# A change to a kernel

A Trainium2 kernel in raw Bass. Each change is traced through the code before it is run; then its result is given, and at the end why.

## The inputs

From the reference program:

~~~python
kernel_name = 'mk_conv_seq_d4_conv_nhwc512_r4_fe2bd6'
~~~

The reference program's inputs, by name, type and shape:

~~~text
x: float32 [8, 16, 16, 128]
L0_conv_Wq: float32 [128, 16]
L0_conv_bq: float32 [16]
L0_conv_Wk: float32 [128, 16]
L0_conv_bk: float32 [16]
L0_conv_Wv: float32 [128, 128]
L0_conv_bv: float32 [128]
L0_conv_gamma: float32 [1]
L1_conv_w1: float32 [2, 8, 16, 16]
L1_conv_b1: float32 [2, 8, 16]
L1_conv_w2: float32 [2, 8, 16, 16]
L1_conv_b2: float32 [2, 8, 16]
L2_conv_Wq: float32 [128, 16]
L2_conv_bq: float32 [16]
L2_conv_Wk: float32 [128, 16]
L2_conv_bk: float32 [16]
L2_conv_Wv: float32 [128, 128]
L2_conv_bv: float32 [128]
L2_conv_gamma: float32 [1]
L3_conv_gn_gamma: float32 [128]
L3_conv_gn_beta: float32 [128]
L3_conv_wq: float32 [128, 128]
L3_conv_bq: float32 [128]
L3_conv_wk: float32 [128, 128]
L3_conv_bk: float32 [128]
L3_conv_wv: float32 [128, 128]
L3_conv_bv: float32 [128]
L3_conv_wo: float32 [128, 128]
L3_conv_bo: float32 [128]
~~~

## The kernel

This version passes the check below. Parts that the changes do not touch are left out, as marked.

~~~python
from collections import namedtuple
from contextlib import ExitStack
import numpy as np
import concourse.bass as bass
from concourse import mybir
BATCH, HEIGHT, WIDTH, C = 8, 16, 16, 128
TOKENS = HEIGHT * WIDTH
TILE = 128
TILES = TOKENS // TILE
LAYERS = 4
MIXER, NORMED = 1, 3
CQ = C // 8
CV = C + 1
BLOCKS, BS = 8, 16
GROUPS = 32
MEMBERS = C // GROUPS
SHRINK = 0.01
WARM_UP = [TOKENS, TOKENS, TILE]
EPS = 1e-6
SCALE3 = 1.0 / float(np.sqrt(np.float32(C)))
FMAX = 3.0e38
ROWS = [[0, 8, 1, 2, 3, 13, 14, 15], [4, 5, 6, 7, 9, 10, 11, 12]]
XT_LOADS = [(0, 1), (1, 2), (2, 4), (4, BATCH)]
X_LOADS = [(0, 2), (2, BATCH)]
FIXED = 4
HALF = (TILE // 2 + FIXED // 2, TILE // 2)
SUMS = sum(HALF)
FREQ = 2 * SUMS
def frequency_orders():
    pairs, backward = [], []
    for rows in ROWS:
        fixed, first, second = [], [], []
        for h in rows:
            for v in range(WIDTH):
                partner = (-h % HEIGHT, -v % WIDTH)
                if partner == (h, v):
                    fixed.append((h, v))
                elif partner not in first:
                    first.append((h, v))
                    second.append(partner)
# ... lines 41 to 46 left out
def shape_constants():
    def cas(a, n):
        t = 2.0 * np.pi * ((a % n) / n)
        return np.cos(t) + np.sin(t)
# ... lines 51 to 56 left out
        def table(order):
            return np.array([[cas(w * v, WIDTH) if h == g else 0.0 for g, v in order]
                             for h, w in tokens])
# ... lines 60 to 64 left out
    places = np.tile(np.eye(size), (GROUPS, 1))
# ... lines 66 to 70 left out
CONSTANTS = ["cas", "forward", "backward", "mask", "group_ones"]
CONSTANT_WIDTHS = [C, FREQ, TILES * TILE, C, C]
Job = namedtuple("Job", "layer image")
JOBS = [Job(layer, image) for layer in range(LAYERS) for image in range(BATCH)]
JOBS.insert(NORMED * BATCH, None)
SLOTS = len(JOBS) + 1
LAST = JOBS[-1]
def job_at(slot, back):
    return JOBS[slot - back] if 0 <= slot - back < len(JOBS) else None
def attends(job):
    return job is not None and job.layer != MIXER
def mixes(job):
    return job is not None and job.layer == MIXER
def scales(job):
    return attends(job) and job.layer > MIXER
def is_plain(job):
    return attends(job) and job.layer != NORMED
def by_age(now, plain, normed):
    if is_plain(job_at(now, plain)):
        return job_at(now, plain)
    last = job_at(now, normed)
    return last if last is not None and last.layer == NORMED else None
WHOLE, BY_HALVES = (slice(0, C),), (slice(0, C // 2), slice(C // 2, C))
def array_columns(slot):
    between = mixes(job_at(slot, 2)) and by_age(slot, 4, 3) is None
    return BY_HALVES if between else WHOLE
def shared(image):
    return image >= BATCH // 2
def made_by_others(image):
    alone = sum(not shared(i) for i in range(image + 1))
    return image + 1 + alone, image + 1 - alone
TURNS = [9, 10, 13, 16]
def plain_pair(job):
    return is_plain(job) and job.image % PAIR == 0
def nth(job):
    before = job.layer - (job.layer > MIXER)
    return (0 if mixes(job) else before * BATCH) + job.image + 1
PREPARED = {5: ["mixer0", "mixer1"], 7: ["mixer2", "mixer3"], 19: ["weights3", "values3"],
            21: ["bias3"]}
PAIR = 2
def completed_pair(job):
    if job is None or job.layer != NORMED - 1 or job.image % PAIR != PAIR - 1:
        return None
    return job.image // PAIR
HC = C // 2
HC = C // 2
GROUP = 32
GROUPED = C // GROUP
COLUMNS = ["b1k", "b1n", "b2k", "b2n", "gn_gamma", "gn_beta", "bq3", "bv3",
           "gamma0", "gamma2", "bq0", "bk0", "bq2", "bk2"]
EARLY = 2 * GROUP + len(COLUMNS) + MEMBERS
def prepared_until(slot):
    return sum(len(names) for now, names in PREPARED.items() if now <= slot)
def build(nc, x_rows_d, early_d, ident_d, constants_d, values0_d, values_d,
          blocks_d, layer3_d, out):
    fp32 = mybir.dt.float32
    ALU = mybir.AluOpType
    ACT = mybir.ActivationFunctionType
    ctx = ExitStack()
    with ctx:
        def sb(name, shape):
            return ctx.enter_context(nc.sbuf_tensor(name, shape, fp32))
        def sem(name):
            return ctx.enter_context(nc.semaphore(name))
# ... lines 135 to 192 left out
        banks = ctx.enter_context(nc.psum_tensor("banks", [128, 8, 512], fp32))
        def half(job):
            return job.image % 2
        QUARTER_BANKS = [0, 1, 6, 7]
        def energy_bank(job):
            return banks[:, half(job), :]
        def energy_quarter(job, group):
            at = half(job) * TILE
            return banks[:, QUARTER_BANKS[group], at:at + TILE]
        def energy_pair(job, tile):
            at, column_at = QUARTER_BANKS[2 * tile], half(job) * TILE
            return banks[:, at:at + 2, column_at:column_at + TILE]
# ... lines 205 to 209 left out
        def prepared_strip(k):
            return banks[:, 2, k * TOKENS:k * TOKENS + C + 3]
        def group_bank(pair):
            return banks[:, 3 if pair < 2 else 6, 0:PAIR * 2 * MEMBERS * 3]
        def g_bank(job):
            return banks[:, 7 if job.image == 0 else 4, 0:TOKENS]
        def y_bank(job):
            return banks[:, half(job), 0:TOKENS]
        def result_bank(job):
            return banks[:, 4 if job.image >= BATCH - PAIR else 6 + half(job), 0:TOKENS]
        def turned_bank(k):
            return banks[:, 6 + k if k < 2 else 5, :]
        next_to_last_turned_bank, next_to_last_mixed_bank = banks[:, 6, :], banks[:, 3, 0:TOKENS]
        def last_turned_bank(tile):
            return banks[:, 5 if tile else 7, 0:TOKENS].rearrange("p (m t) -> p m t", m=TILES)
        def last_mixed_bank(tile):
            return banks[:, 0 if tile else 2, 0:TILE]
# ... lines 227 to 269 left out
        def channels_first(job):
            if job.layer == 0:
                return xt_in[:, job.image, :]
            if job.layer == NORMED:
                return normed[:, job.image % 4, :]
            return stream[:, job.image, :]
        def wait_channels_first(engine, job):
            if job.layer == 0:
                engine.wait_ge(xt_loaded[[e > job.image for _, e in XT_LOADS].index(True)], 16)
            elif job.layer == NORMED:
                engine.wait_ge(normed_ready, job.image + 1)
            else:
                engine.wait_ge(layer_done[MIXER], job.image + 1)
        def strided(t, start, step, length):
            at = t[:, start:start + 1]
            return bass.AP(at.tensor, at.offset, [list(at.ap[0]), [step, 2], [1, length]])
        def flat(t):
            return t.rearrange("p t k -> p (t k)")
        def halves(columns):
            return columns.rearrange("p (a b) -> p a b", a=2)
        block = ctx.enter_context(nc.Block())
        def load_xt(engine, k):
            begin, end = (EARLY * (i > 0) + i * TOKENS for i in XT_LOADS[k])
            engine.dma_start(early[:, begin:end], early_d[:, begin:end]).then_inc(
                xt_loaded[k], 16)
        def load_x(engine, k):
            begin, end = X_LOADS[k]
            at = TILES * C
            engine.dma_start(rows[:, begin:end].rearrange("p b t c -> p (b t c)"),
                             x_rows_d[:, begin * at:end * at]).then_inc(x_loaded[k], 16)
        def store(engine, i, at, tokens):
            engine.dma_start(out[:, i, at:at + tokens],
                             stream[:, i, at:at + tokens]).then_inc(stored, 16)
        @block.sync
        def _(sp):
            for k in range(len(XT_LOADS)):
                load_xt(sp, k)
            sp.dma_start(blocks[:, :, :, :], blocks_d).then_inc(blocks_loaded, 16)
            sp.dma_start(constants[:, :], constants_d).then_inc(constants_loaded, 16)
            for i in range(BATCH - 1):
                sp.wait_ge(layer_done[NORMED], i + 1)
                store(sp, i, 0, TOKENS)
            sp.wait_ge(last_done, 1)
            store(sp, BATCH - 1, 0, TILE)
            sp.wait_ge(stored, (BATCH + 1) * 16)
        @block.gpsimd
        def _(pool):
            def attention_rows():
                pool.wait_ge(xt_loaded[0], 16)
                for row, name in ((bq3_rows, "bq3"), (bv3_rows, "bv3")):
                    pool.tensor_copy(row[:, :], column[name].to_broadcast([C, C])).then_inc(
                        rows3_ready, 1)
# ... lines 322 to 344 left out
            def scale_probs(job):
                at = job.image % 4
                for tile in range(TILES):
                    pool.wait_ge(inverse_ready, (nth(job) - 1) * TILES + tile + 1)
                    pool.tensor_tensor(probs[:, half(job), tile, :], probs[:, half(job), tile, :],
                                       inverse[:, at, tile:tile + 1].to_broadcast([TILE, TOKENS]),
                                       ALU.mult).then_inc(scaled_ready, 1)
# ... lines 352 to 369 left out
            def activate_other(job):
                i = job.image
                pool.wait_ge(first_ready, i + 1)
                if i >= 2:
                    pool.wait_ge(y_psum, i - 1)
                for side in range(1 if shared(i) else 2):
                    own = slice(side * HC, (side + 1) * HC)
                    pool.tensor_scalar(
                        halves(hidden[HC:C, half(job), side]),
                        strided(first[own, half(job)], SUMS, -SUMS, SUMS),
                        column["b1n"][own], 0.0, ALU.add, ALU.max).then_inc(other_act_ready, 1)
            def normalize(job):
                i = job.image
                pool.wait_ge(scale_steps, (i // PAIR + 1) * 4)
                if i >= 4:
                    pool.wait_ge(energy_psum, nth(job) - 4)
                pool.tensor_scalar(normed[:, i % 4, :], stream[:, i, :], gn_scale[:, i:i + 1],
                                   gn_shift[:, i:i + 1], ALU.mult, ALU.add).then_inc(
                                       normed_ready, 1)
            def slot(now):
                this, ahead, weighed = job_at(now, 0), job_at(now, -1), by_age(now, 2, 1)
                scale_pair = completed_pair(job_at(now, 6))
                if ahead is not None and ahead.layer == NORMED:
                    normalize(ahead)
                if scale_pair is not None:
                    norm_scales(scale_pair)
                if scales(weighed) and weighed != LAST:
                    scale_probs(weighed)
                if mixes(this):
                    activate_other(this)
            pool.memset(minus_half[:, :], -0.5).then_inc(pool_constants, 1)
# ... lines 401 to 406 left out
        def _(pe):
            def product(parts, out_rows, weights, moving):
                for own in parts:
                    mm = nc.tensor.matmul(out_rows[own], weights[:, own], moving, start=True,
                                          stop=True)
                return mm
            def small_products(b, wq_t, bk_wk_t, bq, bq_rows):
                bk, wk_t = bk_wk_t[:, 0:1], bk_wk_t[:, 1:C + 1]
                nc.tensor.matmul(b[:, 0:C + 1], wq_t, bk_wk_t, start=True, stop=True)
                nc.tensor.matmul(b[:, C + 1:C + 2], wk_t, bq, start=True, stop=True)
                return nc.tensor.matmul(b[:, C + 2:C + 3], bq_rows, bk, start=True, stop=True)
# ... lines 418 to 445 left out
            def project_u(job):
                wait_channels_first(pe, job)
                pe.wait_ge(u_ready, nth(job) - 1)
                if job.image == 0:
                    pe.wait_ge(weights_ready[NORMED], 1)
                nc.tensor.matmul(u_bank, uw[:, 0:C], channels_first(job), start=True,
                                 stop=True).then_inc(u_psum, 1)
            def project_pair(job, now):
                if prepared_until(now):
                    pe.wait_ge(strip_taken, prepared_until(now))
                if job == Job(MIXER + 1, 0):
                    pe.wait_ge(values_loaded, 16)
                    pe.wait_ge(z_ready, BATCH)
                elif job.image > 0:
                    pe.wait_ge(u_ready, nth(job) - 1)
                for i in range(PAIR):
                    wait_channels_first(pe, Job(job.layer, job.image + i))
                    source = channels_first(Job(job.layer, job.image + i))
                    for which in range(2):
                        weights = (plain2 if job.layer else plain0)[:, which * GROUP:][:, 0:GROUP]
# ... lines 466 to 473 left out
            def project_v(job):
                if job.image == 0:
                    pe.wait_ge(group_ready, 2)
                    pe.wait_ge(weights_ready[NORMED], 5)
                pe.wait_ge(v_ready, nth(job) - 1)
                for tile in range(TILES):
                    mm = nc.tensor.matmul(value_bank[:, tile * CV:(tile + 1) * CV],
                                          channels_first(job)[:, tile * TILE:(tile + 1) * TILE],
                                          vw[NORMED][:, :], start=True, stop=True)
                mm.then_inc(v_psum, 1)
            def values_of_pair(job):
                if job.image == 0:
                    pe.wait_ge(weights_ready[job.layer], 1)
                if job == Job(MIXER + 1, 0):
                    pe.wait_ge(first_ready, BATCH)
                elif job.image > 0:
                    pe.wait_ge(v_ready, nth(job) - 1)
                if job == Job(NORMED - 1, BATCH - PAIR):
                    pe.wait_ge(group_ready, 1)
                for i in range(PAIR):
                    source = channels_first(Job(job.layer, job.image + i))
                    for tile in range(TILES):
                        mm = nc.tensor.matmul(plain_value_bank[:, i, tile],
                                              source[:, tile * TILE:(tile + 1) * TILE],
                                              vw[job.layer][:, 0:C], start=True, stop=True)
                mm.then_inc(v_psum, PAIR)
            def energies(job):
                pe.wait_ge(u_ready, nth(job))
                if job.image == 0:
                    pe.wait_ge(negated_ready, (nth(job) - 1) * TILES)
                for tile in range(TILES):
                    mm = nc.tensor.matmul(
                        energy_bank(job)[:, tile * TOKENS:(tile + 1) * TOKENS],
                        u[:, half(job), tile, :], channels_first(job), start=True, stop=True)
                mm.then_inc(energy_psum, 1)
            def energies_of_pair(job):
                pe.wait_ge(u_ready, nth(job) + PAIR - 1)
                if job == Job(MIXER + 1, 0):
                    pe.wait_ge(layer_done[MIXER], BATCH - PAIR)
                    pe.wait_ge(y_ready, BATCH)
                elif job.image > 0:
                    pe.wait_ge(negated_ready, (nth(job) - 1) * TILES)
                at = job.image // PAIR % 2
                for i in range(PAIR):
                    for group in range(GROUPED):
                        own = slice(group * GROUP, group * GROUP + CQ)
                        mm = nc.tensor.matmul(
                            energy_quarter(Job(job.layer, job.image + i), group),
                            qk[own, at, 0, i], qk[own, at, 1, i], start=True, stop=True)
                mm.then_inc(energy_psum, PAIR)
            def transpose_probs(job):
                if job == JOBS[0]:
                    pe.wait_ge(ident_loaded, 16)
                if nth(job) > 1:
                    pe.wait_ge(probs_t_ready, nth(job) - 1)
                if job == Job(MIXER + 1, 0):
                    pe.wait_ge(turned_ready, BATCH // PAIR)
                ready = scaled_ready if scales(job) else probs_ready
                before = (nth(job) - 1 - (BATCH if scales(job) else 0)) * TILES
                for tile in range(TILES):
                    pe.wait_ge(ready, before + tile + 1)
                    for m in range(TILES):
                        at = m * TOKENS + tile * TILE
                        mm = nc.tensor.transpose(
                            probs_t_bank[:, at:at + TILE],
                            probs[:, half(job), tile, m * TILE:(m + 1) * TILE], ident)
                mm.then_inc(probs_t_psum, 1)
            def mix_values(job):
                pe.wait_ge(probs_t_ready, nth(job))
                pe.wait_ge(v_ready, nth(job))
                n, i = job
                if i > 0:
                    pe.wait_ge(layer_done[n], i)
                elif n == NORMED:
                    pe.wait_ge(layer_done[n - 1], BATCH)
                elif n == MIXER + 1:
                    pe.wait_ge(layer_done[MIXER], BATCH)
                values_of = v[:, i]
                if n == 0:
                    for tile in range(TILES):
                        for m in range(TILES):
                            mm = nc.tensor.matmul(
                                mixed_bank[:, tile * C:(tile + 1) * C],
                                probs_t[:, half(job), m, tile * TILE:(tile + 1) * TILE],
                                values_of[:, m, 0:C], start=(m == 0), stop=(m == TILES - 1))
                else:
                    for m in range(TILES):
                        mm = nc.tensor.matmul(mixed_bank, values_of[:, m, 0:C],
                                              probs_t[:, half(job), m, :],
                                              start=(m == 0), stop=(m == TILES - 1))
                mm.then_inc(mixed_psum, 1)
            def transpose_last(tile):
                if tile > 0:
                    pe.wait_ge(probs_t_ready, nth(LAST) - 2)
                pe.wait_ge(last_scaled, tile + 1)
                for m in range(TILES):
                    mm = nc.tensor.transpose(
                        last_turned_bank(tile)[:, m],
                        probs[:, half(LAST), tile, m * TILE:(m + 1) * TILE], ident)
                mm.then_inc(last_turned_psum, 1)
            def transpose_next_to_last():
                job = JOBS[-2]
                pe.wait_ge(turned_ready, BATCH // PAIR)
                pe.wait_ge(group_ready, BATCH // PAIR)
                pe.wait_ge(scaled_ready, (nth(job) - BATCH) * TILES)
                for tile in range(TILES):
                    for m in range(TILES):
                        at = m * TOKENS + tile * TILE
                        mm = nc.tensor.transpose(
                            next_to_last_turned_bank[:, at:at + TILE],
                            probs[:, half(job), tile, m * TILE:(m + 1) * TILE], ident)
                mm.then_inc(probs_t_psum, 1)
            def mix_next_to_last():
                job = JOBS[-2]
                pe.wait_ge(next_to_last_copied, 1)
                pe.wait_ge(v_ready, nth(LAST))
                for m in range(TILES):
                    mm = nc.tensor.matmul(next_to_last_mixed_bank, v[:, job.image, m, 0:C],
                                          probs_t[:, half(job), m, :],
                                          start=(m == 0), stop=(m == TILES - 1))
                mm.then_inc(next_to_last_mixed, 1)
            def mix_last(tile):
                pe.wait_ge(last_turned_ready, tile + 1)
                pe.wait_ge(u_ready, nth(LAST))
                pe.wait_ge(v_ready, nth(LAST))
                for m in range(TILES):
                    mm = nc.tensor.matmul(
                        last_mixed_bank(tile), v[:, LAST.image, m, 0:C],
                        probs_t[:, half(LAST), m, tile * TILE:(tile + 1) * TILE],
                        start=(m == 0), stop=(m == TILES - 1))
                mm.then_inc(last_mixed, 1)
            def forward_tokens(job, parts):
                i = job.image
                pe.wait_ge(layer_done[0], i + 1)
                if i == 0:
                    pe.wait_ge(constants_loaded, 16)
                    pe.wait_ge(u_ready, BATCH)
                    pe.wait_ge(strip_taken, prepared_until(BATCH))
                sums_and_differences = halves(z_bank)
                at = 0
                for tile in range(TILES):
                    pairs = HALF[tile]
                    mm = product(parts, sums_and_differences[:, :, at:at + pairs],
                                 rows[:, i, tile, :],
                                 halves(views["forward"][:, 2 * at:2 * (at + pairs)]))
                    at += pairs
                mm.then_inc(z_psum, 1)
            def first_product(job, parts):
                i = job.image
                pe.wait_ge(z_ready, i + 1)
                if i == 0:
                    pe.wait_ge(mixer_ready, 2)
                    pe.wait_ge(v_ready, BATCH)
                else:
                    pe.wait_ge(first_ready, i)
                b = w_bank
                product(parts, b[:, 0:SUMS], mixer[:, 0], z[:, half(job), 0:SUMS])
                product(parts, b[:, SUMS:FREQ], mixer[:, 1],
                        z[:, half(job), SUMS:FREQ]).then_inc(w_psum, 1)
            def second_product(job):
                i = job.image
                pe.wait_ge(act_ready, (i + 1) * 2)
                by_pool, by_act = made_by_others(i)
                pe.wait_ge(other_act_ready, by_pool)
                if by_act > 0:
                    pe.wait_ge(last_act_ready, by_act)
                if i == 0:
                    pe.wait_ge(mixer_ready, 6)
                if i < 2:
                    pe.wait_ge(negated_ready, BATCH * TILES)
                else:
                    pe.wait_ge(y_ready, i - 1)
                skip = FIXED // 2
                for tile, (at, step) in enumerate(((0, SUMS + skip), (HALF[0], SUMS))):
                    for side in range(2):
                        o = y_bank(job)[side * HC:(side + 1) * HC, tile * TILE:(tile + 1) * TILE]
                        mm = nc.tensor.matmul(
                            halves(o), second[:, side],
                            strided(hidden[:, half(job), side], at, step, TILE // 2),
                            start=True, stop=True)
                mm.then_inc(y_psum, 1)
            def backward_channels(job, parts):
                i = job.image
                pe.wait_ge(y_ready, i + 1)
                if i == 0:
                    pe.wait_ge(turned_ready, 2)
                elif i == 1:
                    pe.wait_ge(layer_done[0], BATCH)
                else:
                    pe.wait_ge(g_ready, i)
                if i == BATCH - 1:
                    pe.wait_ge(layer_done[MIXER], i)
                for tile in range(TILES):
                    mm = product(parts, g_bank(job)[:, tile * C:(tile + 1) * C],
                                 y[:, half(job), tile * TILE:(tile + 1) * TILE], views["cas"])
                mm.then_inc(g_psum, 1)
            def turn(k):
                pe.wait_ge(layer_done[0], (k + 1) * PAIR)
                if k < 2:
                    pe.wait_ge(negated_ready, BATCH * TILES)
                elif k == 2:
                    pe.wait_ge(probs_t_ready, BATCH)
                else:
                    pe.wait_ge(turned_ready, k)
                for i in range(PAIR):
                    for tile in range(TILES):
                        at = i * TOKENS + tile * TILE
                        mm = nc.tensor.transpose(turned_bank(k)[:, at:at + TILE],
                                                 rows[:, k * PAIR + i, tile, :], ident)
                mm.then_inc(turned_psum, 1)
            def backward_tokens(job, parts):
                i = job.image
                pe.wait_ge(g_ready, i + 1)
                if i < 2:
                    pe.wait_ge(turned_ready, i + 1)
                else:
                    pe.wait_ge(layer_done[MIXER], i - 1)
                for tile in range(TILES):
                    mm = product(parts, result_bank(job)[:, tile * TILE:(tile + 1) * TILE],
                                 g[:, half(job), tile, :],
                                 views["backward"][:, tile * TILE:(tile + 1) * TILE])
                mm.then_inc(back_psum, 1)
            def share_stats(pair):
                pe.wait_ge(placed_ready, pair + 1)
                if pair < 2:
                    pe.wait_ge(v_ready, (BATCH + BATCH - PAIR) + pair * PAIR)
                elif pair > 2:
                    pe.wait_ge(group_ready, pair)
                nc.tensor.matmul(group_bank(pair), views["group_ones"],
                                 placed[:, pair].rearrange("p c m s -> p (c m s)"),
                                 start=True, stop=True).then_inc(group_psum, 1)
            def slot(now):
                this, back1, back2, back3 = (job_at(now, k) for k in range(4))
                parts = array_columns(now)
                shared_pair = completed_pair(job_at(now, 5))
                last_mixes = back3 == Job(MIXER, BATCH - 1)
                if plain_pair(back2) and not last_mixes:
                    energies_of_pair(back2)
                if mixes(this):
                    forward_tokens(this, parts)
                if attends(back1) and not is_plain(back1) and back1 != LAST:
                    energies(back1)
                if plain_pair(this):
                    project_pair(this, now)
                if last_mixes:
                    energies_of_pair(back2)
                if attends(this) and not is_plain(this):
                    project_u(this)
                if plain_pair(back1) and not (mixes(back2) or mixes(job_at(now, 4))):
                    values_of_pair(back1)
                if shared_pair == 0:
                    share_stats(shared_pair)
                if now in PREPARED:
                    pe.wait_ge(u_ready, nth(this))
                    for k, name in enumerate(PREPARED[now]):
                        prepare(name, k)
                if mixes(back2) and by_age(now, 4, 3):
                    second_product(back2)
                if by_age(now, 4, 3):
                    mix_values(by_age(now, 4, 3))
                if shared_pair is not None and shared_pair > 0:
                    share_stats(shared_pair)
                if mixes(back3):
                    backward_channels(back3, parts)
                if mixes(back2) and not by_age(now, 4, 3):
                    second_product(back2)
                if mixes(this):
                    first_product(this, parts)
                if attends(this) and not is_plain(this):
                    project_v(this)
                if this == LAST:
                    energies(this)
                if plain_pair(back1) and mixes(back2):
                    values_of_pair(back1)
                if last_mixes:
                    values_of_pair(this)
                if now == TURNS[3]:
                    turn(3)
                if mixes(back3):
                    backward_tokens(back3, parts if mixes(this) else WHOLE)
                if by_age(now, 3, 2):
                    transpose_probs(by_age(now, 3, 2))
                if now in TURNS[0:3]:
                    turn(TURNS.index(now))
            pe.wait_ge(warm_up_ready, 1)
            for width in WARM_UP:
                nc.tensor.matmul(banks[:, 0, 0:width], warm_up[:, 0:C], warm_up[:, 0:width],
                                 start=True, stop=True)
            for now in range(len(JOBS)):
                slot(now)
            transpose_next_to_last()
            mix_values(JOBS[-3])
            mix_next_to_last()
            for tile in range(TILES):
                transpose_last(tile)
            for tile in range(TILES):
                mix_last(tile)
        @block.scalar
        def _(act):
            def move_u(job):
                act.wait_ge(u_psum, nth(job))
                nc.scalar.activation(flat(u[:, half(job)]), u_bank, ACT.Identity,
                                     bias=uw[:, C:C + 1]).then_inc(u_ready, 1)
            def move_pair(job):
                act.wait_ge(u_psum, nth(job) + PAIR - 1)
                for which, name in enumerate(("bq", "bk")):
                    move = nc.scalar.activation(
                        qk[:, job.image // PAIR % 2, which], qk_bank[:, which], ACT.Identity,
                        bias=column[f"{name}{job.layer}"])
                move.then_inc(u_ready, PAIR)
            def exponents(job):
                for tile in range(TILES):
                    act.wait_ge(negated_ready, (nth(job) - 1) * TILES + tile + 1)
                    if tile == 0 and nth(job) > 2:
                        act.wait_ge(inverse_ready, (nth(job) - 2) * TILES)
                    nc.scalar.activation(probs[:, half(job), tile, :], negated[:, half(job), tile, :],
                                         ACT.Exp, bias=lowest[:, half(job), tile:tile + 1],
                                         scale=-1.0,
                                         accum_out=total[:, half(job), tile:tile + 1]).then_inc(
                                             probs_ready, 1)
            def move_probs(job):
                act.wait_ge(probs_t_psum, nth(job))
                nc.scalar.activation(flat(probs_t[:, half(job)]), probs_t_bank,
                                     ACT.Copy).then_inc(probs_t_ready, 1)
            def move_z(job):
                act.wait_ge(z_psum, job.image + 1)
                nc.scalar.activation(z[:, half(job)], z_bank, ACT.Copy).then_inc(z_ready, 1)
            def move_of_sums(job):
                act.wait_ge(w_psum, job.image + 1)
                nc.scalar.activation(of_sums[:, half(job)], w_bank[:, 0:SUMS],
                                     ACT.Copy).then_inc(of_sums_ready, 1)
            def activate_last(job):
                i = job.image
                act.wait_ge(first_ready, i + 1)
                act.wait_ge(y_psum, i - 1)
                nc.scalar.activation(
                    halves(hidden[HC:C, half(job), 1]),
                    strided(first[HC:C, half(job)], SUMS, -SUMS, SUMS), ACT.Relu,
                    bias=column["b1n"][HC:C]).then_inc(last_act_ready, 1)
            def shrink_top(job):
                act.wait_ge(y_psum, job.image + 1)
                nc.scalar.activation(y_top[:, half(job)], y_bank(job), ACT.Relu,
                                     bias=y_bias[:, 0:1]).then_inc(y_top_ready, 1)
            def move_g(job):
                act.wait_ge(g_psum, job.image + 1)
                nc.scalar.activation(flat(g[:, half(job)]), g_bank(job),
                                     ACT.Copy).then_inc(g_ready, 1)
            def move_turned(k):
                act.wait_ge(turned_psum, k + 1)
                nc.scalar.activation(flat(stream[:, k * PAIR:(k + 1) * PAIR]), turned_bank(k),
                                     ACT.Copy).then_inc(turned_ready, 1)
            def slot(now):
                this, back1, back2, back3 = (job_at(now, k) for k in range(4))
                if by_age(now, 4, 3):
                    move_probs(by_age(now, 4, 3))
                if mixes(this):
                    move_z(this)
                if now - 1 in TURNS[0:2]:
                    move_turned(TURNS.index(now - 1))
                if mixes(back3):
                    move_g(back3)
                if attends(this) and not is_plain(this):
                    move_u(this)
                if by_age(now, 2, 1):
                    exponents(by_age(now, 2, 1))
                if plain_pair(this):
                    move_pair(this)
                if mixes(back2):
                    shrink_top(back2)
                if mixes(this):
                    move_of_sums(this)
                if mixes(back1) and shared(back1.image):
                    activate_last(back1)
                if now - 1 in TURNS[2:]:
                    move_turned(TURNS.index(now - 1))
            act.dma_start(values0[:, 0:C], values0_d[:, 0:C]).then_inc(values0_loaded, 16)
            act.wait_ge(warm_up_ready, 1)
            nc.scalar.activation(act_warm[:, :], warm_up[:, 0:1], ACT.Exp)
            act.dma_start(values0[:, C:2 * C], values0_d[:, C:2 * C]).then_inc(bias0_loaded, 16)
            act.dma_start(ident, ident_d).then_inc(ident_loaded, 16)
            act.wait_ge(xt_loaded[0], 16)
            for now in range(SLOTS):
                slot(now)
                if now == 0:
                    load_x(act, 0)
                    act.dma_start(values[:, :], values_d).then_inc(values_loaded, 16)
                    load_x(act, 1)
                if now == 3:
                    act.dma_start(layer3[:, :], layer3_d).then_inc(layer3_loaded, 16)
            for tile in range(TILES):
                act.wait_ge(last_turned_psum, tile + 1)
                nc.scalar.activation(probs_t[:, half(LAST), :, tile * TILE:(tile + 1) * TILE],
                                     last_turned_bank(tile), ACT.Copy).then_inc(
                                         last_turned_ready, 1)
            act.wait_ge(last_done, 2)
            store(act, BATCH - 1, TILE, TILE)
        @block.vector
        def _(dve):
            def attention_weights(b):
                nc.vector.tensor_scalar(uw[:, :], b[:, 1:C + 2], -SCALE3, None,
                                        ALU.mult).then_inc(weights_ready[3], 1)
                nc.vector.tensor_scalar(vw[3][:, C:CV], b[:, 0:1], SCALE3, None,
                                        ALU.mult).then_inc(weights_ready[3], 1)
                nc.vector.tensor_scalar(vb[3][:, C:CV], b[:, C + 2:C + 3], SCALE3, None,
                                        ALU.mult).then_inc(weights_ready[3], 1)
            def gated_values(n):
                loaded = values0 if n == 0 else values
                gamma = column["gamma0" if n == 0 else "gamma2"]
                dve.wait_ge(values0_loaded if n == 0 else values_loaded, 16)
                nc.vector.tensor_scalar(vw[n][:, 0:C], loaded[:, 0:C], gamma, None,
                                        ALU.mult).then_inc(weights_ready[n], 1)
                if n == 0:
                    dve.wait_ge(bias0_loaded, 16)
                nc.vector.tensor_scalar(vb[n][:, 0:C], loaded[:, C:2 * C], gamma,
                                        None, ALU.mult).then_inc(weights_ready[n], 1)
            def take_prepared(name, k, made):
                dve.wait_ge(strip_psum, made)
                b = prepared_strip(k)
                if name == "weights3":
                    attention_weights(b)
                elif name == "values3":
                    nc.vector.tensor_copy(vw[3][:, 0:C], b[:, 0:C]).then_inc(weights_ready[3], 1)
                elif name == "bias3":
                    dve.wait_ge(values_loaded, 16)
                    nc.vector.tensor_tensor(vb[3][:, 0:C], b[:, 0:C], values[:, 2 * C:3 * C],
                                            ALU.add).then_inc(weights_ready[3], 1)
                else:
                    k = int(name[-1])
                    if k < 2:
                        nc.vector.tensor_copy(mixer[:, k], b[:, 0:C]).then_inc(mixer_ready, 1)
                    else:
                        at = (k - 2) * HC
                        nc.vector.tensor_copy(second[at:at + HC, 0], b[0:HC, 0:HC])
                        nc.vector.tensor_copy(second[at:at + HC, 1], b[HC:C, HC:C]).then_inc(
                            mixer_ready, 1)
                if name == "mixer3":
                    for k, sign in ((0, -1.0), (1, 1.0)):
                        nc.vector.tensor_scalar(y_bias[:, k:k + 1], b[:, C:C + 1], column["b2n"],
                                                sign * SHRINK, ALU.add, ALU.add).then_inc(
                                                    mixer_ready, 1)
                made = {"weights3": (weights_ready[3], 3), "values3": (weights_ready[3], 4),
                        "bias3": (weights_ready[3], 5), "mixer3": (mixer_ready, 6)}
                ready, count = made.get(name, (mixer_ready, int(name[-1]) + 1))
                dve.wait_ge(ready, count)
                nc.vector.sem_inc(strip_taken, 1)
            def move_v(job):
                if job.image == 0:
                    dve.wait_ge(weights_ready[NORMED], 5)
                dve.wait_ge(v_psum, nth(job))
                nc.vector.tensor_tensor(
                    v[:, job.image], value_bank.rearrange("p (t k) -> p t k", t=TILES),
                    vb[NORMED][:, :].unsqueeze(1).to_broadcast([TILE, TILES, CV]),
                    ALU.add).then_inc(v_ready, 1)
            def move_pair_of_v(job):
                i = job.image
                if i == 0:
                    dve.wait_ge(weights_ready[job.layer], 2)
                dve.wait_ge(v_psum, nth(job) + PAIR - 1)
                nc.vector.tensor_tensor(
                    v[:, i:i + PAIR, :, 0:C].rearrange("p i t c -> p (i t) c"),
                    plain_value_bank.rearrange("p i t c -> p (i t) c"),
                    vb[job.layer][:, 0:C].unsqueeze(1).to_broadcast([TILE, PAIR * TILES, C]),
                    ALU.add).then_inc(v_ready, PAIR)
            def negate_energies(job):
                if job.layer == NORMED:
                    dve.wait_ge(v_ready, nth(job))
                dve.wait_ge(energy_psum, nth(job) + (PAIR - 1 if plain_pair(job) else 0))
                for tile in range(TILES):
                    if is_plain(job):
                        nc.vector.tensor_scalar(
                            negated[:, half(job), tile, :].rearrange("p (t k) -> p t k", t=TILES),
                            energy_pair(job, tile), -1.0, FMAX, ALU.mult, ALU.min,
                            accum_out=lowest[:, half(job), tile:tile + 1]).then_inc(
                                negated_ready, 1)
                        continue
                    nc.vector.tensor_scalar(
                        negated[:, half(job), tile, :],
                        energy_bank(job)[:, tile * TOKENS:(tile + 1) * TOKENS],
                        v[:, job.image, tile, C:CV], FMAX, ALU.subtract, ALU.min,
                        accum_out=lowest[:, half(job), tile:tile + 1]).then_inc(negated_ready, 1)
            def invert_total(job, tile):
                dve.wait_ge(probs_ready, (nth(job) - 1) * TILES + tile + 1)
                nc.vector.reciprocal(inverse[:, job.image % 4, tile:tile + 1],
                                     total[:, half(job), tile:tile + 1]).then_inc(
                                         inverse_ready, 1)
            def add_residual(job):
                n, i = job
                dve.wait_ge(mixed_psum, nth(job))
                if n == 0:
                    if i in (X_LOADS[0][0], X_LOADS[1][0]):
                        dve.wait_ge(x_loaded[0 if i == 0 else 1], 16)
                    dve.wait_ge(inverse_ready, nth(job) * TILES)
                    for tile in range(TILES):
                        add = nc.vector.scalar_tensor_tensor(
                            rows[:, i, tile, :], mixed_bank[:, tile * C:(tile + 1) * C],
                            inverse[:, i % 4, tile:tile + 1], rows[:, i, tile, :], ALU.mult,
                            ALU.add)
                else:
                    if n == NORMED:
                        dve.wait_ge(normed_ready, i + 1)
                    add = nc.vector.tensor_tensor(stream[:, i, :], mixed_bank,
                                                  stream[:, i, :], ALU.add)
                add.then_inc(layer_done[n], 1)
            def copy_next_to_last():
                dve.wait_ge(probs_t_psum, nth(LAST) - 1)
                nc.vector.tensor_copy(flat(probs_t[:, half(JOBS[-2])]),
                                      next_to_last_turned_bank).then_inc(next_to_last_copied, 1)
            def add_next_to_last_residual():
                dve.wait_ge(next_to_last_mixed, 1)
                own = stream[:, JOBS[-2].image, :]
                nc.vector.tensor_tensor(own, next_to_last_mixed_bank, own, ALU.add).then_inc(
                    layer_done[NORMED], 1)
            def scale_last(tile):
                dve.wait_ge(inverse_ready, (nth(LAST) - 1) * TILES + tile + 1)
                nc.vector.tensor_scalar(
                    probs[:, half(LAST), tile, :], probs[:, half(LAST), tile, :],
                    inverse[:, LAST.image % 4, tile:tile + 1], None, ALU.mult).then_inc(
                        last_scaled, 1)
            def add_last_residual(tile):
                dve.wait_ge(last_mixed, tile + 1)
                own = stream[:, LAST.image, tile * TILE:(tile + 1) * TILE]
                nc.vector.tensor_tensor(own, last_mixed_bank(tile), own, ALU.add).then_inc(
                    last_done, 1)
            def channel_stats(job):
                i = job.image
                dve.wait_ge(layer_done[NORMED - 1], i + 1)
                nc.vector.bn_stats(stats[:, i].rearrange("p e s -> p (e s)"),
                                   stream[:, i, :]).then_inc(stats_ready, 1)
            def place_stats(pair):
                dve.wait_ge(stats_ready, (pair + 1) * PAIR)
                shape = [C, PAIR * 2, MEMBERS, 3]
                own = stats[:, pair * PAIR:(pair + 1) * PAIR].rearrange("p i e s -> p (i e) s")
                nc.vector.tensor_tensor(placed[:, pair], own.unsqueeze(2).to_broadcast(shape),
                                        places.unsqueeze(1).unsqueeze(3).to_broadcast(shape),
                                        ALU.mult).then_inc(placed_ready, 1)
            def group_stats(pair):
                dve.wait_ge(group_psum, pair + 1)
                per_image = 2 * MEMBERS * 3
                for k in range(PAIR):
                    found = nc.vector.bn_aggr(
                        group[:, pair * PAIR + k],
                        group_bank(pair)[:, k * per_image:(k + 1) * per_image])
                found.then_inc(group_ready, 1)
                dve.wait_ge(group_ready, pair + 1)
                this = slice(pair * PAIR, (pair + 1) * PAIR)
                nc.vector.tensor_scalar(group_var[:, this], group[:, this, 1], EPS, None,
                                        ALU.add).then_inc(group_var_ready, 1)
            def shrink(job):
                i = job.image
                dve.wait_ge(y_top_ready, i + 1)
                if i == 0:
                    dve.wait_ge(mixer_ready, 6)
                nc.vector.scalar_tensor_tensor(
                    y[:, half(job)], y_bank(job), y_bias[:, 1:2], y_top[:, half(job)], ALU.add,
                    ALU.min).then_inc(y_ready, 1)
            def partners_results(job):
# ... lines 1030 to 1041 left out
            def activate(job):
                i = job.image
                dve.wait_ge(first_ready, i + 1)
                if i >= 2:
                    dve.wait_ge(y_psum, i - 1)
                for side in range(2):
                    own = slice(side * HC, (side + 1) * HC)
                    nc.vector.tensor_scalar(hidden[0:HC, half(job), side], first[own, half(job)],
                                            column["b1k"][own], 0.0, ALU.add, ALU.max).then_inc(
                                                act_ready, 1)
            def add_turned(job):
                i = job.image
                dve.wait_ge(back_psum, i + 1)
                dve.wait_ge(turned_ready, i // PAIR + 1)
                nc.vector.tensor_tensor(stream[:, i, :], result_bank(job), stream[:, i, :],
                                        ALU.add).then_inc(layer_done[MIXER], 1)
            def slot(now):
                this, back1, back2, back3 = (job_at(now, k) for k in range(4))
                shared_pair = completed_pair(job_at(now, 5))
                weighed, mixed = by_age(now, 2, 1), by_age(now, 4, 3)
                if plain_pair(back2) or scales(weighed) and not is_plain(weighed):
                    negate_energies(weighed)
                if plain_pair(back1):
                    move_pair_of_v(back1)
                if shared_pair == 0:
                    group_stats(shared_pair)
                for k, name in enumerate(PREPARED.get(now, [])):
                    take_prepared(name, k, prepared_until(now))
                if weighed is not None:
                    invert_total(weighed, 0)
                if plain_pair(weighed):
                    invert_total(weighed, 1)
                if mixed is not None:
                    add_residual(mixed)
                if shared_pair is not None and shared_pair > 0:
                    group_stats(shared_pair)
                if mixes(back2):
                    shrink(back2)
                if attends(this) and not is_plain(this):
                    move_v(this)
                if weighed is not None and not plain_pair(weighed):
                    invert_total(weighed, 1)
                if mixes(this):
                    partners_results(this)
                    activate(this)
                if mixed is not None and mixed.layer == NORMED - 1:
                    channel_stats(mixed)
                if completed_pair(mixed) is not None:
                    place_stats(completed_pair(mixed))
                if mixes(back3):
                    add_turned(back3)
                if plain_pair(back2):
                    negate_energies(back1)
                if this == LAST:
                    negate_energies(this)
# ... lines 1097 to 1111 left out
def kernel(**inputs):
# ... lines 1113 to 1115 left out
    tables = {k: t.astype(np.float32) for k, t in shape_constants().items()}
    def side_by_side(parts):
        return np.ascontiguousarray(np.concatenate(parts, axis=1))
    def grouped(bias):
        return np.tile(np.pad(bias, (0, GROUP - CQ)), GROUPED)
    def rows(bias):
        return np.broadcast_to(bias[None, :], (C, C))
    def stacked(w):
        return w.transpose(1, 2, 0, 3).reshape(C, 2, BS)
# ... lines 1125 to 1149 left out
    args = [nc.dram_tensor(f"in_{n}", t.shape, mybir.dt.float32, kind="ExternalInput").ap()
            for n, t in arrays.items()]
    out = nc.dram_tensor("out", (C, BATCH, TOKENS), mybir.dt.float32,
# ... lines 1153 to 1158 left out
~~~

## The check

Each version is built for the chip and then run in the instruction-level simulator with its race detector on. The run must end, and the outputs must be finite and agree with the reference within bounds. A version can fail by a data race, a semaphore race, a deadlock, NaN or inf, wrong values, a read of memory that it has not written, or a refusal by the build. The simulator fills memory that was never written with NaN and refuses most reads of bytes that still belong to an earlier tile. The race detector takes semaphore waits and drains, with what follows from them, as order. Queue order serves between TensorE's matmuls and transposes, except in the row-tile case below; on another engine it does not order a compute instruction's write after an earlier compute instruction's read, whatever the distance. It also counts as data races, when nothing orders them, two engines on one PSUM bank and 32-partition quadrant, reads included; two matmuls from different row tiles of one tiling mode into one bank and quadrant; and two Pool instructions in which different Q7 cores both read or both write the same 16 partitions, the cores being counted from each operand's start partition. A wait on an engine's compute instruction covers its earlier compute instructions. Most reads of SBUF or PSUM bytes last written under another tensor's name are refused, padding included.

## Change 1, to the kernel above

~~~diff
--- before.py
+++ after.py
@@ -719,7 +719,7 @@
                     energies_of_pair(back2)
                 if attends(this) and not is_plain(this):
                     project_u(this)
-                if plain_pair(back1) and not (mixes(back2) or mixes(job_at(now, 4))):
+                if plain_pair(back1) and job_at(now, 4) != Job(MIXER, BATCH - 1):
                     values_of_pair(back1)
                 if shared_pair == 0:
                     share_stats(shared_pair)
@@ -743,14 +743,12 @@
                     project_v(this)
                 if this == LAST:
                     energies(this)
-                if plain_pair(back1) and mixes(back2):
-                    values_of_pair(back1)
                 if last_mixes:
                     values_of_pair(this)
                 if now == TURNS[3]:
                     turn(3)
                 if mixes(back3):
-                    backward_tokens(back3, parts if mixes(this) else WHOLE)
+                    backward_tokens(back3, WHOLE if now == TURNS[3] else parts)
                 if by_age(now, 3, 2):
                     transpose_probs(by_age(now, 3, 2))
                 if now in TURNS[0:3]:
@@ -828,6 +826,9 @@
                     move_probs(by_age(now, 4, 3))
                 if mixes(this):
                     move_z(this)
+                last_mixes = back3 == Job(MIXER, BATCH - 1)
+                if last_mixes:
+                    move_pair(this)
                 if now - 1 in TURNS[0:2]:
                     move_turned(TURNS.index(now - 1))
                 if mixes(back3):
@@ -836,7 +837,7 @@
                     move_u(this)
                 if by_age(now, 2, 1):
                     exponents(by_age(now, 2, 1))
-                if plain_pair(this):
+                if plain_pair(this) and not last_mixes:
                     move_pair(this)
                 if mixes(back2):
                     shrink_top(back2)
~~~

### Trace

1. The hunks, in order.
 - PE, early `values_of_pair(back1)`: new guard. Touches the plain value bank, `stream` reads and `v_psum`.
 - PE, late `values_of_pair(back1)` under `mixes(back2)`: removed.
 - PE, `backward_tokens`: new rule for `parts`. Touches `result_bank`, `g`, `back_psum`.
 - ACT: `move_pair(this)` comes before `move_turned`, `move_g` and `exponents` where `last_mixes` holds. Touches `qk`, `qk_bank`, `u_psum`, `u_ready`.
 - ACT: the old `move_pair` gains `and not last_mixes`.

2. Slot table. Layer 0 is slots 0-7, layer 1 is 8-15, layer 2 is 16-23, None is 24, layer 3 is 25-32. `plain_pair(back1)` holds at 1, 3, 5, 7, 17, 19, 21, 23. The old guard dropped 17 (back2 = 15) and 19 (job 15 four back). The new one drops only 19, where job_at(19, 4) = Job(1,7). Job(2,2) is still served by `values_of_pair(this)` in slot 18, Job(2,0) once, early in 17. Each pair is issued exactly once, so the `v_psum` counts hold.

3. Does the early call in slot 17 lose a wait? It keeps `weights_ready[2]` >= 1 and `first_ready` >= 8. Its source is `stream[:, 0]` and `stream[:, 1]`, for which it has no wait of its own. `project_pair(Job(2,0))` in PE slot 16 waited `layer_done[MIXER]` >= 1 and 2. The reads are ordered.

4. Is the value bank free by then? Its definition is left out. `first_product(Job(1,0))` waits `v_ready` >= 8 before writing `w_bank`, and this call waits `first_ready` >= 8, which points to one shared bank. `first_product(i)` rewrites `w_bank` on `first_ready` >= i and `z_ready` >= i+1, so the `first_ready` count covers image i-1's DVE readers. `partners_results` is left out, so the ACT read needs its own check: `move_of_sums(Job(1,7))` is in ACT slot 15, before `activate_last(Job(1,6))`, and `second_product(Job(1,6))` in PE slot 16 waits `last_act_ready` for the latter. Both readers are behind. Skipping the waits of `backward_channels(6)` and `second_product(7)` costs nothing here.

5. Could the bank be one that slot 17 then overwrites? Bank 4 holds g and the result of image 6, bank 1 holds y of image 7, and bank 5 holds turn 3. Layer 0 uses 0, 1, 6, 7 for energies; the waits put `probs_t_bank` with 5, `mixed_bank` with 4 and the strip bank 2 with z. Bank 3 remains, and `share_stats(0)` into bank 3 waits `v_ready` >= 14, which agrees. No clash follows from the printed lines.

6. DVE slot 17: `move_pair_of_v` waits `v_psum` >= 10 (nth 9, plus 1), then `shrink(7)` and `add_turned(6)`. That wait no longer covers `second_product(7)`. `shrink(7)` has `y_top_ready` >= 8, which ACT gives after `y_psum` >= 8; this also covers the slot 16 read of `y` half 1. `add_turned(6)` has `back_psum` >= 7. The next bank write, Job(2,2) in slot 18, waits `v_ready` >= 10.

7. Can PE hang at the new place? `first_ready` 8 comes from DVE slot 15. The call of `gated_values(2)` is left out, but DVE waits `weights_ready[2]` >= 2 at the start of its slot 17, so the first increment precedes that and needs no later PE work. No cycle.

8. `backward_tokens` runs in slots 11-18. In 11-15 `this` mixes, so `parts` as before; 16 is WHOLE both ways. In 18, job_at(18, 2) = Job(2,0), so `array_columns` gives WHOLE. Only 17 changes, image 6, to BY_HALVES. Output partitions 0:64 and 64:128 of bank 4, stationary `g[:, 0, tile, 0:64]` and `64:128`, K = 128. Both halves start at row 0, so they are column tiles, not row tiles. Each has `start=True, stop=True` with no accumulation pending; the Trainium skill's PSUM page says such a start clears bits, not data. `.then_inc` sits on the last matmul. `g_ready` >= 7 frees bank 4 of its g contents. Values are the same.

9. ACT slot 18: `back3` is already unpacked. `move_pair(Job(2,2))` waits `u_psum` >= 12. Could it starve `move_g(7)`? PE slot 18 issues `project_pair` before anything needing ACT slot 18; it needs `u_ready` >= 10 (ACT slot 16), `strip_taken` 4 and `layer_done[MIXER]` >= 4 (some of `project_pair` is left out). `energies_of_pair(Job(2,0))` needs `u_ready` >= 10, `layer_done[MIXER]` >= 6 and `y_ready` >= 8, all from slot 17 or before. No loop.

10. Does the earlier write hit `qk` still being read? It writes index 2//2 % 2 = 1, while `energies_of_pair(Job(2,0))` reads index 0. Index 1 was last read for Job(0,6) in PE slot 8, behind the `u_psum` wait. The old call is suppressed only in 18, so `u_ready` still reaches 12 once, which `prepare` awaits in slot 19. `exponents(Job(2,0))` and `move_g(7)` keep their waits.

11. Weighing: no fault found. The riskiest new access is the value write early in slot 17, closed by `pe.wait_ge(first_ready, BATCH)`; what remains is the hidden bank definition. The forecast is that the check is passed.

Verdict before the run: it passes the check (chance of passing: 94 in 100).

### Result

The version passed the check.

## Why change 1 passed

A near version deadlocked:

~~~text
DeadlockException: Deadlock detected!
simulate(): machine quiescent with 50 timeline(s) still parked — deadlock:
  core 0 I-125: parked on SemWait { wait: SyncWait { sync_type: semaphore, id: 139, ant_name: Some("inverse_ready"), wait_mode: sem_ge_imm, wait_value: Some(17), wait_reg: None }, receive_overhead_ns: 35 }
  core 0 I-1344: parked on SemWait { wait: SyncWait { sync_type: semaphore, id: 159, ant_name: Some("g_psum"), wait_mode: sem_ge_imm, wait_value: Some(8), wait_reg: None }, receive_overhead_ns: 8 }
[cut]
~~~

From that version to this one:

~~~diff
--- before.py
+++ after.py
@@ -720,5 +720,5 @@
                 if attends(this) and not is_plain(this):
                     project_u(this)
-                if plain_pair(back1) and not mixes(job_at(now, 4)):
+                if plain_pair(back1) and job_at(now, 4) != Job(MIXER, BATCH - 1):
                     values_of_pair(back1)
                 if shared_pair == 0:
~~~

The easiest break is the single issue of `values_of_pair(Job(2,0))`. The body now has no `values_of_pair` under `mixes(back2)`, so only the early guard can issue it. In layer 2, `plain_pair(back1)` holds at slots 17, 19, 21 and 23; the guards differ only in 17. In 17, `job_at(17, 4)` is Job(1,5), which is not `Job(MIXER, BATCH - 1)`, so the call runs. In 19 it is Job(1,7), and that pair, Job(2,2), was already issued by `values_of_pair(this)` in slot 18.

The near guard, `not mixes(job_at(now, 4))`, is false in slots 17 and 19, so Job(2,0) was never issued. DVE slot 17 then waits in `move_pair_of_v` for `v_psum` >= 10, with 8 given. Behind it stand `invert_total` and `shrink(7)`. Pool's `scale_probs(Job(2,0))` needs `inverse_ready` >= 17, the first parked wait. Without `y_ready` 8, PE stops in slot 18 at `energies_of_pair`, before `backward_channels(7)`, so `move_g(7)` waits for `g_psum` >= 8, the second. The DVE and PE waits are not printed, so they are likely.

The moved write is ordered by `pe.wait_ge(first_ready, BATCH)` and, for ACT's bank read, by slot 16's `last_act_ready` wait. The deciding rule comes from the code: a wait passes only if its increments are issued.

The trace in hindsight. The forecast was right. Step 2 decided it: it walked the guard over every slot and found each pair issued exactly once, which is what the near version lacks. Steps 3, 4 and 6 gave the orderings of the moved call. Step 5 placed the value bank by elimination, because its definition is left out, and step 4's shared bank is an inference from the waits. Step 7 leaned on the unprinted call of `gated_values(2)`, and step 9 noted that part of `project_pair` is left out. The clean run settles the doubts about a bank clash and a hang for the simulator only; nothing was run on a chip.

To carry over. When two guarded calls are merged into one, list every slot where the new guard holds and check that each job is issued exactly once, since one missing producer stalls every engine that waits on its semaphore for a count that is then not reached. Then check which waits the moved call now precedes.
